# A change to a kernel

A Trainium2 kernel in Tile. Each change is traced through the code before it is run; then its result is given, and at the end why.

## The inputs

From the reference program:

~~~python
kernel_name = 'mk_prb_d1_jaxref_r4_e43d69'
_drawn_inputs = setup_inputs
def setup_inputs(seed: int=0):
    np.random.seed(seed)
    _w = jnp.asarray
    def _L0_attn_setup():
        import jax, jax.numpy as jnp
        import numpy as np
        import math
        D_MODEL = 256
        NUM_HEADS = 16
        D_HEAD = D_MODEL // NUM_HEADS
        N_FREQ = D_HEAD // 2 + 1
        COMPRESSION_RATIO = 0.5
        def _spectral_filter(t, mask):
            tf = jnp.fft.rfft(t, axis=-1)
            tf = tf * mask
            return jnp.fft.irfft(tf, n=t.shape[-1], axis=-1).astype(t.dtype)
        key = jax.random.key(seed)
        k_x, k_qkv, k_out, k_b, k_m = jax.random.split(key, 5)
        B, S = (2, 512)
        x = jax.random.normal(k_x, (B, S, D_MODEL), dtype=jnp.float32)
        w_qkv = jax.random.normal(k_qkv, (D_MODEL, 3 * D_MODEL), dtype=jnp.float32) / math.sqrt(D_MODEL)
        w_out = jax.random.normal(k_out, (D_MODEL, D_MODEL), dtype=jnp.float32) / math.sqrt(D_MODEL)
        b_out = jax.random.normal(k_b, (D_MODEL,), dtype=jnp.float32) * 0.01
        init_logit = math.log(COMPRESSION_RATIO / (1.0 - COMPRESSION_RATIO))
        mask_logits = init_logit + 0.1 * jax.random.normal(k_m, (N_FREQ,), dtype=jnp.float32)
        return {'x': x, 'w_qkv': w_qkv, 'w_out': w_out, 'b_out': b_out, 'mask_logits': mask_logits}
    _L0_attn_in = _L0_attn_setup()
    def _L0_ffn_setup():
        import jax, jax.numpy as jnp
        import numpy as np
        import math
        BETA = 0.9
        THRESHOLD = 1.0
        NUM_STEPS = 5
        ALPHA = 2.0
        @jax.custom_vjp
        def spike_fn(u):
            return (u > 0).astype(u.dtype)
        def _spike_fwd(u):
            return (spike_fn(u), u)
        def _spike_bwd(u, g):
            s = jnp.pi / 2.0 * ALPHA * u
            return (g * (ALPHA / 2.0) / (1.0 + s * s),)
        spike_fn.defvjp(_spike_fwd, _spike_bwd)
        key = jax.random.key(seed)
        k1, k2, k3 = jax.random.split(key, 3)
        n_embd = 256
        x = jax.random.normal(k1, (4, 512, n_embd), dtype=jnp.float32)
        W_fc = jax.random.normal(k2, (4 * n_embd, n_embd), dtype=jnp.float32) / math.sqrt(n_embd)
        W_proj = jax.random.normal(k3, (n_embd, 4 * n_embd), dtype=jnp.float32) / math.sqrt(4 * n_embd)
        return {'x': x, 'W_fc': W_fc, 'W_proj': W_proj}
    _L0_ffn_in = _L0_ffn_setup()
    _d = {'L0_attn_x': _L0_attn_in['x'], 'L0_attn_w_qkv': _L0_attn_in['w_qkv'], 'L0_attn_w_out': _L0_attn_in['w_out'], 'L0_attn_b_out': _L0_attn_in['b_out'], 'L0_attn_mask_logits': _L0_attn_in['mask_logits'], 'L0_ffn_W_fc': _L0_ffn_in['W_fc'], 'L0_ffn_W_proj': _L0_ffn_in['W_proj']}
    _x0 = _d['L0_attn_x']
    _d['L0_attn_x'] = jax.random.normal(jax.random.fold_in(jax.random.key(seed), 1), (2, 2048, 256), dtype=_x0.dtype)
    del _x0
    return _d
def setup_inputs(seed=0):
    import zlib
    import numpy as np
    out = dict(_drawn_inputs(seed))
    spreads = {}
    factors = {'L0_attn_b_out': 7.009, 'L0_attn_mask_logits': 35.705}
    for name, (base, spread) in spreads.items():
        noise = np.random.default_rng([zlib.crc32(name.encode()), seed]).standard_normal(out[name].shape)
        drawn = base * np.exp(spread * noise) if base else spread * noise
        out[name] = jnp.asarray(drawn.astype(out[name].dtype))
    for name, factor in factors.items():
        out[name] = (out[name] * factor).astype(out[name].dtype)
    return out
~~~

## The kernel

This version passes the check below.

~~~python
import math
from collections import deque
from contextlib import ExitStack, contextmanager, nullcontext
import numpy as np
import concourse.bass as bass
import concourse.tile as tile
from concourse import mybir
from concourse.bass import ds
from concourse.masks import make_identity
from concourse._compat import with_exitstack
F32 = mybir.dt.float32
FR = mybir.dt.float32r
I32 = mybir.dt.int32
AF = mybir.ActivationFunctionType
ALU = mybir.AluOpType
AX = mybir.AxisListType
B, S, D = 2, 2048, 256
H, DH = 16, 16
FF = 1024
P = 128
CH = 512
NCHB = S // CH
KT = S // P
NPR = H // 2
HS = S // 2
VW = 3 * DH
BETA, NSTEP = 0.9, 5
EPS = 1e-5
SHIFT = 30.0
PRO = ('0L 0t 0T w 1L', '0q 0Q 1t 0k 1T 0K w 0v 0V 2L 0n 0m w 1q 1Q 2t 1k 2T 1K w 1v 1V 3L 1n 1m w 2q 2Q 3t 2k 3T 2K w 2v 2V w 2n 2m 3k 3K w 3v 3V f 3m u 3q f f 3Q f f 3n f f f f')
RATE = 0.37
@with_exitstack
def block_kernel(ctx: ExitStack, tc: tile.TileContext, x, w_qkv, w_out, b_out, mask_logits, w_fc, w_proj, basis, out):
    nc = tc.nc
    PSUM = bass.MemoryType.PSUM
    xf = x.rearrange("b s d -> (b s) d")
    of = out.rearrange("b s d -> (b s) d")
    qd = tc.dram_tile([B, H, 2 * DH + 2, S], F32, name="qd")
    kd = tc.dram_tile([B, H, 2 * DH, S], F32, name="kd")
    vd = tc.dram_tile([B, NPR, P, KT * 2 * DH], F32, name="vd")
    ad = tc.dram_tile([B, H, S, DH], F32, name="ad")
    xd = tc.dram_tile([B * NCHB, P, 2 * CH], F32, name="xd")
    based = tc.dram_tile([B * S, D], F32, name="based")
    const = ctx.enter_context(tc.tile_pool(name="const", bufs=1))
    run = ctx.enter_context(ExitStack())
    fp = run.enter_context(tc.tile_pool(name="fp", bufs=1))
    ps_a = run.enter_context(tc.tile_pool(name="ps_a", bufs=1, space=PSUM))
    ps_f = run.enter_context(tc.tile_pool(name="ps_f", bufs=1, space=PSUM))
    qp = run.enter_context(tc.tile_pool(name="qp", bufs=2))
    def f32(ap):
        return ap.bitcast(F32)
    def copy(eng, dst, src):
        (nc.scalar.copy if eng is nc.scalar else eng.tensor_copy)(dst, src)
    def split(hi, lo, src, eng):
        copy(eng, hi, src)
        nc.vector.tensor_tensor(lo, src, f32(hi), ALU.subtract)
    def mm3(o, ah, al, bh, bl, first, last):
        nc.tensor.matmul(o, al, bh, start=first, stop=False)
        nc.tensor.matmul(o, ah, bl, start=False, stop=False)
        nc.tensor.matmul(o, ah, bh, start=False, stop=last)
    def bank_fill(name):
        return ps_f.tile([P, 512], F32, tag="f", name=name)
    wq_h = const.tile([P, 2, 3 * D], FR, tag="wq_h", name="wq_h")
    wq_l = const.tile([P, 2, 3 * D], FR, tag="wq_l", name="wq_l")
    wo_h = const.tile([P, 2, D], FR, tag="wo_h", name="wo_h")
    wo_l = const.tile([P, 2, D], FR, tag="wo_l", name="wo_l")
    fc_h = const.tile([P, 2, FF], FR, tag="fc_h", name="fc_h")
    fc_l = const.tile([P, 2, FF], FR, tag="fc_l", name="fc_l")
    pj_h = const.tile([P, 8, D], FR, tag="pj_h", name="pj_h")
    pj_l = const.tile([P, 8, D], FR, tag="pj_l", name="pj_l")
    bo = const.tile([P, D], F32, tag="bo", name="bo")
    near = const.tile([1, 1], I32, tag="near", name="near")
    km = const.tile([H, B], F32, tag="km", name="km")
    ok = const.tile([H, 2 * B + 2], F32, tag="ok", name="ok")
    nhalf = const.tile([P, 4], F32, tag="nhalf", name="nhalf")
    hones = const.tile([P, 2, H], FR, tag="hones", name="hones")
    kss = [const.tile([P, S], FR, tag=f"ks_{i}", name=f"ks_{i}") for i in range(2)]
    vps = [const.tile([P, KT * VW + DH], F32, tag=f"vp_{i}", name=f"vp_{i}") for i in range(2)]
    ident = const.tile([P, P], F32, tag="ident", name="ident")
    kmx = {}
    def load_x(c, wk, queue, bufs):
        t = wk.tile([P, 4, D], F32, tag="x", name=f"x_{c}", bufs=bufs)
        queue.dma_start(t, xf[c * CH:(c + 1) * CH, :].rearrange("(j p) d -> p j d", p=P))
        return t
    def project(c, xt, bank, ev, wk):
        b, cb = divmod(c, NCHB)
        cols = slice(cb * CH, (cb + 1) * CH)
        t_ = {}
        def norm():
            st = wk.tile([P, 4, 6], F32, tag="st", name=f"st_{c}")
            mv = wk.tile([P, 4, 2], F32, tag="mv", name=f"mv_{c}")
            for j in range(4):
                nc.vector.bn_stats(st[:, j, :], xt[:, j, :])
                nc.vector.bn_aggr(mv[:, j, :], st[:, j, :])
            ve = wk.tile([P, 4], F32, tag="ve", name=f"ve_{c}")
            nc.vector.tensor_scalar_add(ve, mv[:, :, 1], EPS)
            rs = wk.tile([P, 4], F32, tag="rs", name=f"rs_{c}")
            nc.gpsimd.tensor_tensor(rs, ve, nhalf, ALU.pow)
            t2 = wk.tile([P, 4], F32, tag="t2", name=f"t2_{c}")
            nc.vector.tensor_mul(t2, rs, rs)
            nc.vector.tensor_mul(t2, t2, ve)
            nc.vector.tensor_scalar(t2, t2, -0.5, 1.5, ALU.mult, ALU.add)
            nc.vector.tensor_mul(rs, rs, t2)
            t_["xn"] = wk.tile([P, 4, D], F32, tag="xn", name=f"xn_{c}")
            for j in range(4):
                nc.vector.tensor_scalar(t_["xn"][:, j, :], xt[:, j, :], mv[:, j, 0:1], rs[:, j:j + 1], ALU.subtract, ALU.mult)
        def turn(o):
            if o == 0:
                t_["xh"] = wk.tile([P, 2, CH], FR, tag="xh", name=f"xh_{c}")
                t_["xl"] = wk.tile([P, 2, CH], FR, tag="xl", name=f"xl_{c}")
            t = bank(f"xt_{c}_{o}")
            for j in range(4):
                nc.tensor.transpose(t[:, j * P:(j + 1) * P], t_["xn"][:, j, o * P:(o + 1) * P], ident)
            xT = xt[:, 2 * o:2 * o + 2, :]
            copy(ev, xT, t.rearrange("p (j d) -> p j d", j=2))
            split(t_["xh"][:, o, :], t_["xl"][:, o, :], xT.rearrange("p j d -> p (j d)"), nc.vector)
            if o == 1:
                nc.sync.dma_start(xd[c], xt.rearrange("p j d -> p (j d)"))
        def q_or_k(w, g):
            col = w * D + g * P
            t = bank(f"qk_{c}_{w}_{g}")
            for o in range(2):
                mm3(t, wq_h[:, o, col:col + P], wq_l[:, o, col:col + P], t_["xh"][:, o, :], t_["xl"][:, o, :], o == 0, o == 1)
            th = wk.tile([P, CH], FR, tag="qh", name=f"qh_{c}_{w}_{g}", bufs=2)
            tl = wk.tile([P, CH], FR, tag="ql", name=f"ql_{c}_{w}_{g}", bufs=2)
            split(th, tl, t, ev)
            dst = (qd, kd)[w][b, 8 * g:8 * g + 8]
            for n, part in enumerate((th, tl)):
                nc.sync.dma_start(dst[:, n * DH:(n + 1) * DH, cols], f32(part))
            sq = t_["sq", w, g] = wk.tile([P, CH], FR, tag=f"sq{2 * w * (ev is nc.scalar) + g}", name=f"sq_{c}_{w}_{g}", bufs=1)
            if ev is nc.scalar:
                nc.scalar.activation(sq, t, AF.Square)
            else:
                nc.vector.tensor_mul(sq, f32(th), f32(th))
        def values_of(u):
            if u == 0:
                t_["v"] = wk.tile([P, NPR, 4, 2 * DH], F32, tag="vst", name=f"vst_{c}")
            vst = t_["v"]
            t = bank(f"v_{c}_{u}").rearrange("p (j d) -> p j d", j=2)
            for j in range(2):
                r = (2 * u + j) * P
                for o in range(2):
                    mm3(t[:, j, :], t_["xh"][:, o, r:r + P], t_["xl"][:, o, r:r + P], wq_h[:, o, 2 * D:], wq_l[:, o, 2 * D:], o == 0, o == 1)
                copy(ev, vst[:, :, 2 * u + j, :], t[:, j, :].rearrange("p (r e) -> p r e", e=2 * DH))
            if u == 1:
                n = 4 * 2 * DH
                nc.sync.dma_start(vd[b, :, :, cb * n:(cb + 1) * n].rearrange("r p n -> p r n"), vst.rearrange("p r j n -> p r (j n)"))
        def norms(w):
            t = bank(f"nps_{c}_{w}")
            for g in range(2):
                nc.tensor.matmul(t[0:H, :], hones[:, g, :], t_["sq", w, g], start=g == 0, stop=g == 1)
            if w == 0:
                nq = wk.tile([H, CH], FR, tag="nq", name=f"nq_{c}", bufs=1)
                nc.vector.tensor_scalar_mul(nq, t[0:H, :], -0.505)
                nc.sync.dma_start(qd[b, :, 2 * DH, cols], f32(nq))
                return
            if cb == 0:
                kmx[b] = const.tile([H, NCHB], F32, tag=f"kmx_{b}", name=f"kmx_{b}")
            nc.vector.reduce_max(kmx[b][:, cb:cb + 1], t[0:H, :], axis=AX.X)
            if cb == NCHB - 1:
                nc.vector.reduce_max(km[:, b:b + 1], kmx[b], axis=AX.X)
                nc.vector.tensor_scalar_mul(km[:, b:b + 1], km[:, b:b + 1], -0.505)
                kr = wk.tile([H, CH], FR, tag="nq", name=f"kr_{b}", bufs=1)
                nc.vector.tensor_copy(kr, km[:, b:b + 1].to_broadcast((H, CH)))
                nc.sync.dma_start(qd[b, :, 2 * DH + 1, :].rearrange("h (g s) -> h g s", g=NCHB), f32(kr).unsqueeze(1).to_broadcast((H, NCHB, CH)))
        return {"L": norm, "t": lambda: turn(0), "T": lambda: turn(1),
                "q": lambda: q_or_k(0, 0), "Q": lambda: q_or_k(0, 1), "k": lambda: q_or_k(1, 0), "K": lambda: q_or_k(1, 1),
                "v": lambda: values_of(0), "V": lambda: values_of(1), "n": lambda: norms(0), "m": lambda: norms(1)}
    done = set()
    later = deque()
    def vector(n):
        while n and later:
            before = next(i for i in reversed(nc.cur_bb.bb.instructions) if i.engine == mybir.EngineType.DVE)
            try:
                with tc.issue_after(before):
                    next(later[0])
                n -= 1
            except StopIteration:
                later.popleft()
    def range_of(wk):
        for n in range(2 * B):
            b, half = divmod(n, 2)
            sh = wk.tile([H, HS], F32, tag=("x", "xn")[half], name=f"sh_{n}")
            nc.sync.dma_start(sh, qd[b, :, 2 * DH, half * HS:(half + 1) * HS])
            yield nc.vector.tensor_reduce(ok[:, n:n + 1], sh, axis=AX.X, op=ALU.min)
        qm, kn = ok[:, 2 * B:2 * B + 1], ok[:, 2 * B + 1:2 * B + 2]
        yield nc.vector.tensor_reduce(qm, ok[:, 0:2 * B], axis=AX.X, op=ALU.min)
        yield nc.vector.tensor_reduce(kn, km, axis=AX.X, op=ALU.min)
        yield nc.vector.tensor_tensor(qm, qm, kn, ALU.add)
        yield nc.vector.tensor_single_scalar(qm, qm, -SHIFT, op=ALU.is_ge)
        yield nc.vector.memset(kn, 1.0)
        t = bank_fill("near")
        nc.tensor.matmul(t[0:1, 0:1], qm, kn, start=True, stop=True)
        yield nc.vector.tensor_copy(near, t[0:1, 0:1])
    def ffn(c, bank, ev):
        xh = fp.tile([P, 2, CH], FR, tag="fxh", name=f"fxh_{c}")
        xl = fp.tile([P, 2, CH], FR, tag="fxl", name=f"fxl_{c}")
        for o in range(2):
            xT = fp.tile([P, CH], F32, tag="r", name=f"xT_{c}_{o}", bufs=2)
            nc.sync.dma_start(xT, xd[c, :, o * CH:(o + 1) * CH])
            split(xh[:, o, :], xl[:, o, :], xT, nc.vector)
        yield
        for u in range(2):
            row = c * CH + u * 256
            xu = fp.tile([P, 2, D], F32, tag="xb", name=f"xb_{c}_{u}", bufs=2)
            nc.sync.dma_start(xu, xf[row:row + 256, :].rearrange("(j p) d -> p j d", p=P))
            for j in range(2):
                nc.gpsimd.tensor_tensor(xu[:, j, :], xu[:, j, :], bo, ALU.add)
            t0 = u * 256
            hh = fp.tile([P, 8, 256], FR, tag="hh", name=f"hh_{c}_{u}")
            hl = fp.tile([P, 8, 256], FR, tag="hl", name=f"hl_{c}_{u}")
            for g in range(4):
                t = bank(f"h_{c}_{u}_{g}").rearrange("p (f t) -> p f t", f=2)
                for f in range(2):
                    col = (2 * g + f) * P
                    for o in range(2):
                        mm3(t[:, f, :], fc_h[:, o, col:col + P], fc_l[:, o, col:col + P],
                            xh[:, o, t0:t0 + 256], xl[:, o, t0:t0 + 256], o == 0, o == 1)
                r = fp.tile([P, 2, 256], F32, tag="r", name=f"r_{c}_{u}_{g}", bufs=2)
                if ev[1] is nc.scalar:
                    nc.scalar.activation(r, t, AF.Relu)
                else:
                    nc.vector.tensor_scalar_max(r, t, 0.0)
                nc.vector.tensor_mul(r, r, r)
                copy(ev[1], hh[:, 2 * g:2 * g + 2, :], r)
                nc.vector.tensor_tensor(hl[:, 2 * g:2 * g + 2, :], r, f32(hh[:, 2 * g:2 * g + 2, :]), ALU.subtract)
                yield
            t = bank(f"y_{c}_{u}").rearrange("p (j d) -> p j d", j=2)
            for j in range(2):
                for f in range(8):
                    mm3(t[:, j, :], hh[:, f, j * P:(j + 1) * P], hl[:, f, j * P:(j + 1) * P],
                        pj_h[:, f, :], pj_l[:, f, :], f == 0, f == 7)
                    if f in (3, 7) and (j, f) != (1, 7):
                        yield
            y = fp.tile([P, 2, D], F32, tag="y", name=f"y_{c}_{u}")
            nc.vector.tensor_copy(y, t)
            n = fp.tile([P, 2, D], F32, tag="n", name=f"n_{c}_{u}")
            cnt = fp.tile([P, 2, D], F32, tag="cnt", name=f"cnt_{c}_{u}")
            un = fp.tile([P, 2, D], F32, tag="un", name=f"un_{c}_{u}")
            def step(y=y, n=n, cnt=cnt, un=un):
                yield nc.vector.scalar_tensor_tensor(un, n, BETA, y, ALU.mult, ALU.subtract)
                yield nc.vector.scalar_tensor_tensor(n, n, -1.0, un, ALU.is_lt, ALU.add)
                yield nc.vector.scalar_tensor_tensor(cnt, n, -1.0, cnt, ALU.is_lt, ALU.add)
            def lif(u=u, row=row, y=y, n=n, cnt=cnt, xu=xu, step=step):
                yield nc.vector.tensor_scalar_mul(n, y, -1.0)
                yield nc.vector.tensor_single_scalar(cnt, n, -1.0, op=ALU.is_lt)
                for _ in range(1, NSTEP):
                    yield from step()
                yield nc.vector.scalar_tensor_tensor(xu, cnt, 1.0 / NSTEP, xu, ALU.mult, ALU.add)
                nc.sync.dma_start(based[row:row + 256, :].rearrange("(j p) d -> p j d", p=P), xu)
                if u == 1:
                    done.add(("ffn", c))
            later.append(lif())
            yield
    units = [(b, half, pr) for b in range(B) for half in range(2) for pr in range(NPR)]
    stacks = {}
    def load_unit(u):
        b, half, pr = units[u]
        qs = qp.tile([P, HS], FR, tag="qs", name=f"qs_{u}")
        ks, vp = kss[u % 2], vps[u % 2]
        for i in range(2):
            h, r = 2 * pr + i, 64 * i
            ks_, qs_, qh = f32(ks), f32(qs), qd[b, h, :, half * HS:(half + 1) * HS]
            nc.sync.dma_start(ks_[r:r + 2 * DH, :], kd[b, h])
            nc.sync.dma_start(ks_[r + 2 * DH:r + 3 * DH, :], kd[b, h, 0:DH])
            nc.sync.dma_start(qs_[r:r + DH, :], qh[0:DH])
            nc.sync.dma_start(qs_[r + DH:r + 3 * DH + 2, :], qh)
        nc.sync.dma_start(vp[:, 0:KT * VW].rearrange("p (k e) -> p k e", e=VW)[:, :, DH:], vd[b, pr].rearrange("p (k e) -> p k e", e=2 * DH))
        stacks[u] = (qs, ks, vp)
    with ExitStack() as pa:
        wp = pa.enter_context(tc.tile_pool(name="wp", bufs=1))
        ps_p = pa.enter_context(tc.tile_pool(name="ps_p", bufs=6, space=PSUM))
        def bank_pro(name):
            return ps_p.tile([P, 512], F32, tag="b", name=name)
        xp = pa.enter_context(tc.tile_pool(name="xp", bufs=2))
        mk = wp.tile([9, 1], F32, tag="mk", name="mk")
        with nc.allow_non_contiguous_dma(reason="a column of nine values"):
            nc.scalar.dma_start(mk, mask_logits.rearrange("(f o) -> f o", o=1))
        bas = wp.tile([P, 2 * P], F32, tag="bas", name="bas")
        nc.scalar.dma_start(bas, basis)
        xs = {0: load_x(0, xp, nc.sync, 3)}
        wqkv = wp.tile([P, 2, 3 * D], F32, tag="wqkv", name="wqkv")
        nc.sync.dma_start(wqkv, w_qkv.rearrange("(o p) c -> p o c", p=P))
        xs[1] = load_x(1, xp, nc.sync, 3)
        wfc = fp.tile([P, 8, D], F32, tag="hh", name="wfc")
        nc.sync.dma_start(wfc, w_fc.rearrange("(o p) d -> p o d", p=P))
        wpj = fp.tile([P, 2, FF], F32, tag="hl", name="wpj")
        nc.sync.dma_start(wpj, w_proj.rearrange("(o p) f -> p o f", p=P))
        for c in range(2, NCHB):
            xs[c] = load_x(c, xp, nc.sync, 3)
        nc.gpsimd.dma_start(bo, b_out.rearrange("(o c) -> o c", o=1).to_broadcast((P, D)))
        make_identity(nc, ident)
        nc.gpsimd.memset(nhalf, -0.5)
        ones_f = wp.tile([P, 2, H], F32, tag="ones_f", name="ones_f")
        nc.gpsimd.memset(ones_f, 1.0)
        for o in range(2):
            nc.gpsimd.affine_select(out=ones_f[:, o, :], in_=ones_f[:, o, :], compare_op=ALU.is_ge, fill=0.0,
                                    base=16 * 8 * o, channel_multiplier=1, pattern=[[-16, H]])
            nc.gpsimd.affine_select(out=ones_f[:, o, :], in_=ones_f[:, o, :], compare_op=ALU.is_ge, fill=0.0,
                                    base=15 - 16 * 8 * o, channel_multiplier=-1, pattern=[[16, H]])
        nc.vector.tensor_copy(hones, ones_f)
        nc.scalar.activation(mk, mk, AF.Exp, scale=-1.0)
        nc.vector.tensor_scalar_add(mk, mk, 1.0)
        nc.vector.reciprocal(mk, mk)
        cps = bank_pro("cps")
        nc.tensor.matmul(cps[:, 0:1], bas[0:9, P:], mk, start=True, stop=True)
        mb = wp.tile([P, P], F32, tag="mb", name="mb")
        mr = wp.tile([P, 1], F32, tag="mr", name="mr")
        nc.vector.tensor_copy(mr, cps[:, 0:1])
        nc.vector.tensor_scalar(mb, bas[:, 0:P], mr, 0.5, ALU.mult, ALU.mult)
        nc.tensor.matmul(cps[:, P:2 * P], mb, bas[:, 0:P], start=True, stop=True)
        cbd = wp.tile([P, P], F32, tag="cbd", name="cbd")
        nc.vector.tensor_copy(cbd, cps[:, P:2 * P])
        split(wq_h[:, :, 2 * D:], wq_l[:, :, 2 * D:], wqkv[:, :, 2 * D:], nc.scalar)
        wT = wp.tile([P, 2, 2 * D], F32, tag="wT", name="wT")
        tv = wT.rearrange("p a b -> p (a b)").rearrange("p (c o d) -> p c o d", c=4, o=2)
        for h in range(2):
            t = bank_pro(f"wt_{h}")
            for cb in range(2):
                for o in range(2):
                    nc.tensor.transpose(t[:, (2 * cb + o) * P:(2 * cb + o + 1) * P], wqkv[:, o, (2 * h + cb) * P:(2 * h + cb + 1) * P], ident)
            nc.scalar.copy(wT[:, h, :], t)
        for o in range(2):
            t = bank_pro(f"wf_{o}")
            for cb in range(4):
                nc.tensor.matmul(t[:, cb * P:(cb + 1) * P], tv[:, cb, o, :], cbd, start=True, stop=True)
            split(wq_h[:, o, 0:2 * D], wq_l[:, o, 0:2 * D], t, nc.scalar)
        def prepare():
            for o in range(2):
                for g in range(2):
                    t = bank_pro(f"fct_{o}_{g}")
                    for f in range(4):
                        nc.tensor.transpose(t[:, f * P:(f + 1) * P], wfc[:, 4 * g + f, o * P:(o + 1) * P], ident)
                    split(fc_h[:, o, g * 512:(g + 1) * 512], fc_l[:, o, g * 512:(g + 1) * 512], t, nc.scalar)
                    yield
            for g in range(4):
                t = bank_pro(f"pjt_{g}")
                for f in range(2):
                    for o in range(2):
                        nc.tensor.transpose(t[:, (2 * f + o) * P:(2 * f + o + 1) * P], wpj[:, o, (2 * g + f) * P:(2 * g + f + 1) * P], ident)
                split(pj_h[:, 2 * g:2 * g + 2, :], pj_l[:, 2 * g:2 * g + 2, :], t.rearrange("p (f d) -> p f d", f=2), nc.scalar)
                yield
        part = {c: project(c, xs[c], bank_pro, nc.scalar, xp) for c in range(NCHB)}
        use = [bank_pro, nc.scalar]
        first, weights = ffn(0, lambda name: use[0](name), use), prepare()
        def take(order):
            for k in order.split():
                if k == "u":
                    load_unit(0)
                elif k in "wf":
                    next(weights if k == "w" else first)
                else:
                    part[int(k[0])].pop(k[1])()
        take(PRO[0])
        for i in range(2):
            nc.gpsimd.memset(f32(kss[i]), 1.0)
            nc.gpsimd.memset(vps[i], 1.0)
        take(PRO[1])
        assert not any(part.values()) and next(weights, None) is None
        use[:] = [bank_fill, nc.vector]
    ps_s = run.enter_context(tc.tile_pool(name="ps_s", bufs=3, space=PSUM))
    def slot(name):
        return ps_s.tile([P, 2, 512], F32, tag="s", name=name)
    halves = []
    def bank_end(name):
        if not halves:
            t = slot(name)
            halves.extend([t[:, 1, :], t[:, 0, :]])
        return halves.pop()
    pp = run.enter_context(tc.tile_pool(name="pp", bufs=5))
    ap_ = run.enter_context(tc.tile_pool(name="ap", bufs=1))
    wk = run.enter_context(tc.tile_pool(name="wk", bufs=1))
    def project_late(c):
        xt = load_x(c, wk, nc.sync, 1)
        yield
        part = project(c, xt, bank_fill, nc.vector, wk)
        for k in "LtTqQnkKmvV":
            part[k]()
            yield
        if c == B * NCHB - 1:
            later.append(range_of(wk))
    parts = {}
    def outp(b, half, bank, tags):
        bts = {}
        def load(g):
            row = b * S + half * HS + g * 256
            bts[g] = fp.tile([P, 2, D], F32, tag=tags[g], name=f"bt_{b}_{half}_{g}")
            nc.sync.dma_start(bts[g], based[row:row + 256, :].rearrange("(j p) d -> p j d", p=P))
        ahead = len(set(tags))
        for g in range(ahead):
            load(g)
        yield
        def product(t, g, o):
            for j in range(2):
                r = (2 * g + j) * P
                ah, al = parts[b, half][o]
                mm3(t[:, j, :], ah[:, r:r + P], al[:, r:r + P], wo_h[:, o, :], wo_l[:, o, :], (o, j) == (0, 0), (o, j) == (1, 1))
        ts = {}
        if ahead == 4:
            for g in range(4):
                ts[g] = bank(f"o_{b}_{half}_{g}").rearrange("p (j d) -> p j d", j=2)
                product(ts[g], g, 0)
            yield
        for g in range(4):
            row = b * S + half * HS + g * 256
            bt = bts[g]
            if ahead == 4:
                t = ts[g]
            else:
                t = bank(f"o_{b}_{half}_{g}").rearrange("p (j d) -> p j d", j=2)
                product(t, g, 0)
            product(t, g, 1)
            nc.vector.tensor_tensor(bt, t, bt, ALU.add)
            nc.sync.dma_start(of[row:row + 256, :].rearrange("(j p) d -> p j d", p=P), bt)
            if g + ahead < 4:
                load(g + ahead)
            yield
    def normalise(b, half, o, at, lt):
        idx = (b * 2 + half) * 2 + o
        ah = ap_.tile([P, HS], FR, tag=f"ah_{o}", name=f"ah_{idx}")
        al = ap_.tile([P, HS], FR, tag=f"al_{o}", name=f"al_{idx}")
        parts.setdefault((b, half), []).append((ah, al))
        for g in range(4):
            c = slice(g * 256, (g + 1) * 256)
            if not ready(idx):
                yield nc.vector.reciprocal(lt[:, c], lt[:, c])
            yield nc.vector.tensor_mul(at[:, c], at[:, c], lt[:, c])
            yield nc.vector.tensor_copy(ah[:, c], at[:, c])
            yield nc.vector.tensor_tensor(al[:, c], at[:, c], f32(ah[:, c]), ALU.subtract)
        done.add(("norm", idx))
    def ready(idx):
        return idx == 7
    behind = []
    @contextmanager
    def in_order(main=True):
        with tc.issue_after(behind[0]) if behind else nullcontext():
            yield
        if main:
            behind[:] = [next(i for i in reversed(nc.cur_bb.bb.instructions) if i.engine == mybir.EngineType.PE)]
    pts = {}
    def scores(s):
        u, kt, c = s // 32, s // 2 % KT, s % 2
        qs, ks, _ = stacks[u]
        t = slot(f"sc_{s}")
        for i in range(2):
            r = 64 * i
            rows = slice(r, r + 3 * DH + 2)
            nc.tensor.matmul(t[:, i, :], ks[rows, kt * P:(kt + 1) * P], qs[rows, c * 512:(c + 1) * 512], start=True, stop=True)
        pt = pp.tile([P, 2, 512], F32, tag="p", name=f"p_{s}")
        nc.scalar.activation(pt, t, AF.Exp)
        pts[s] = pt
    accs = {}
    def values(g):
        u, kt = divmod(g, KT)
        if kt == 0:
            accs[u] = ps_a.tile([P, 512], F32, tag="acc", name=f"acc_{u}")
        vp = stacks[u][2]
        for q in (1, 2, 3, 0):
            c, i = divmod(q, 2)
            c0 = kt * VW + i * 2 * DH
            nc.tensor.matmul(accs[u][32 * q:32 * q + 32, :], vp[:, c0:c0 + 32], pts[2 * g + c][:, i, :],
                             start=kt == 0, stop=kt == KT - 1, tile_position=(0, 32 * q))
        del pts[2 * g], pts[2 * g + 1]
    tiles = {}
    def drain(u):
        b, half, pr = units[u]
        o, m = divmod(pr, 4)
        if m == 0:
            tiles[o] = (ap_.tile([P, HS], F32, tag="at", name=f"at_{u}"), ap_.tile([P, HS], F32, tag="lt", name=f"lt_{u}"))
        at, lt = tiles[o]
        osb = ap_.tile([P, 512], F32, tag="osb", name=f"osb_{u}")
        acc, orc, end = accs.pop(u), osb, u == len(units) - 1
        copy(nc.scalar if end else nc.vector, osb, acc)
        if ready(u // 4):
            orc = ap_.tile([P, 512], F32, tag="orc", name=f"orc_{u}")
            nc.vector.reciprocal(orc, acc if end else osb)
        for q in range(4):
            c, i = divmod(q, 2)
            rows, cols = slice(32 * m + 16 * i, 32 * m + 16 * i + 16), slice(c * 512, (c + 1) * 512)
            v0, l0 = 32 * q + 16 * (1 - i), 32 * q + 16 * i
            (nc.gpsimd if end else nc.sync).dma_start(at[rows, cols], osb[v0:v0 + 16, :])
            nc.sync.dma_start(lt[rows, cols], orc[l0:l0 + 16, :])
        if m == 3:
            later.append(normalise(b, half, o, at, lt))
    queue = [first, ffn(1, bank_fill, (None, nc.vector)), (0, 0), *[project_late(c) for c in range(NCHB, 2 * NCHB)], ffn(2, bank_fill, (None, nc.vector)), ffn(3, bank_fill, (None, nc.vector)), (0, 1),
             ffn(4, bank_fill, (None, nc.vector)), ffn(5, bank_fill, (None, nc.vector)), (1, 0), ffn(6, bank_fill, (None, nc.vector)), ffn(7, bank_fill, (None, nc.vector))]
    started, turn = {id(first)}, {}
    def start(i):
        if i < len(queue) and not isinstance(queue[i], tuple) and id(queue[i]) not in started:
            started.add(id(queue[i]))
            next(queue[i])
    def advance(period):
        while queue:
            at_ = 0
            if isinstance(queue[0], tuple):
                b, half = queue[0]
                i = b * 2 + half
                if {("norm", 2 * i), ("norm", 2 * i + 1), ("ffn", 2 * i), ("ffn", 2 * i + 1)} <= done:
                    queue[0] = outp(b, half, bank_fill, ("bt_0", "bt_1") * 2)
                    started.add(id(queue[0]))
                else:
                    at_ = 1
                    if at_ == len(queue):
                        return
            start(at_)
            j = at_ + 1
            if j < len(queue) and isinstance(queue[j], tuple):
                j += 1
            key = id(queue[at_])
            turn[key] = turn.get(key, 0) + 1
            if j < len(queue) and turn[key] >= (13 if "ffn" in queue[at_].__name__ else 5):
                start(j)
            try:
                next(queue[at_])
                return
            except StopIteration:
                queue.pop(at_)
    load_unit(1)
    wo = fp.tile([P, 2, D], F32, tag="bt_0", name="wo")
    nc.sync.dma_start(wo, w_out.rearrange("(o p) c -> p o c", p=P))
    split(wo_h, wo_l, wo, nc.vector)
    ns = 32 * len(units)
    npd = ns // 2
    turns = [[("s", s) for s in range(4)]]
    credit = 3.0
    for g in range(npd):
        first = g % KT == 0 and g
        credit += RATE
        turns.append([("s", 2 * g + 4), *[("f", g)] * bool(first), ("v", g), ("s", 2 * g + 5)])
        credit -= bool(first)
        while credit >= 1:
            credit -= 1
            turns[-1].append(("f", g))
    for what, n in (t for turn in turns for t in turn):
        if what == "s" and n < ns:
            with in_order():
                scores(n)
        elif what == "f":
            with in_order(False):
                advance(n)
        elif what == "v":
            with in_order():
                values(n)
            if n % KT == KT - 1:
                u = n // KT
                drain(u)
                if u + 2 < len(units):
                    load_unit(u + 2)
            vector(2)
            if n == npd - KT:
                vector(100)
                assert not queue
                last = outp(B - 1, 1, bank_end, ("y", "n", "cnt", "un"))
                next(last)
    next(last)
    while ("norm", 7) not in done:
        vector(1)
    for _ in last:
        pass
    vector(100)
    run.close()
    with tc.If(nc.values_load(near[0:1, 0:1]) < H):
        with ExitStack() as ge:
            gs = ge.enter_context(tc.tile_pool(name="gs", bufs=1))
            gp = ge.enter_context(tc.tile_pool(name="gp", bufs=1, space=PSUM))
            qf, kf = (t.rearrange("b h e s -> (b h) e s") for t in (qd, kd))
            vf, af = vd.rearrange("b r p n -> (b r) p n"), ad.rearrange("b h s e -> (b h) s e")
            with tc.For_i(0, B * NPR, 1) as r:
                vt = gs.tile([P, KT, 2 * DH], F32, tag="vt", name="g_v")
                nc.sync.dma_start(vt, vf[ds(r, 1)].rearrange("r p (k e) -> (r p) k e", e=2 * DH))
                for i in range(2):
                    qs = gs.tile([3 * DH, S], FR, tag="qs", name=f"g_q_{i}")
                    ks = gs.tile([3 * DH, S], FR, tag="ks", name=f"g_k_{i}")
                    for n, (a, c) in enumerate(((0, 0), (0, 1), (1, 0))):
                        rows = slice(n * DH, (n + 1) * DH)
                        nc.sync.dma_start(f32(qs)[rows, :], qf[ds(2 * r + i, 1), a * DH:(a + 1) * DH, :].rearrange("r e s -> (r e) s"))
                        nc.sync.dma_start(f32(ks)[rows, :], kf[ds(2 * r + i, 1), c * DH:(c + 1) * DH, :].rearrange("r e s -> (r e) s"))
                    for t in range(KT):
                        sc = gp.tile([P, S], F32, tag="sc", name=f"g_s_{i}_{t}")
                        for c in range(S // 512):
                            nc.tensor.matmul(sc[:, c * 512:(c + 1) * 512], qs[:, t * P:(t + 1) * P], ks[:, c * 512:(c + 1) * 512], start=True, stop=True)
                        m = gs.tile([P, 2], F32, tag="m", name=f"g_m_{i}_{t}")
                        nc.vector.reduce_max(m[:, 0:1], sc, axis=AX.X)
                        nc.vector.tensor_scalar_mul(m[:, 0:1], m[:, 0:1], -1.0)
                        pt = gs.tile([P, S], F32, tag="pt", name=f"g_p_{i}_{t}")
                        nc.scalar.activation(pt, sc, AF.Exp, bias=m[:, 0:1])
                        nc.vector.reduce_sum(m[:, 1:2], pt, axis=AX.X)
                        nc.vector.reciprocal(m[:, 1:2], m[:, 1:2])
                        pT = gs.tile([P, S], F32, tag="pT", name=f"g_pT_{i}_{t}")
                        for c in range(S // 512):
                            tr = gp.tile([P, 512], F32, tag="tr", name=f"g_tr_{i}_{t}_{c}")
                            for k in range(4):
                                nc.tensor.transpose(tr[:, k * P:(k + 1) * P], pt[:, (4 * c + k) * P:(4 * c + k + 1) * P], ident)
                            nc.vector.tensor_copy(pT[:, c * 512:(c + 1) * 512], tr)
                        o = gp.tile([P, DH], F32, tag="o", name=f"g_o_{i}_{t}")
                        for k in range(KT):
                            nc.tensor.matmul(o, pT[:, k * P:(k + 1) * P], vt[:, k, i * DH:(i + 1) * DH], start=k == 0, stop=k == KT - 1)
                        on = gs.tile([P, DH], F32, tag="on", name=f"g_on_{i}_{t}")
                        nc.vector.tensor_scalar_mul(on, o, m[:, 1:2])
                        nc.sync.dma_start(af[ds(2 * r + i, 1), t * P:(t + 1) * P, :].rearrange("r s e -> (r s) e"), on)
            for b in range(B):
                for t in range(KT):
                    rows = slice(b * S + t * P, b * S + (t + 1) * P)
                    an = gs.tile([P, H, DH], F32, tag="an", name=f"g_an_{b}_{t}")
                    nc.sync.dma_start(an, ad[b, :, t * P:(t + 1) * P, :].rearrange("h s e -> s h e"))
                    bt = gs.tile([P, D], F32, tag="bt", name=f"g_bt_{b}_{t}")
                    nc.sync.dma_start(bt, based[rows, :])
                    tr = gp.tile([P, 512], F32, tag="tr", name=f"g_at_{b}_{t}")
                    ah = gs.tile([P, 2, P], FR, tag="ah", name=f"g_ah_{b}_{t}")
                    al = gs.tile([P, 2, P], FR, tag="al", name=f"g_al_{b}_{t}")
                    for o in range(2):
                        nc.tensor.transpose(tr[:, o * P:(o + 1) * P], an.rearrange("p h e -> p (h e)")[:, o * P:(o + 1) * P], ident)
                    split(ah, al, tr[:, 0:2 * P].rearrange("p (o s) -> p o s", o=2), nc.vector)
                    op = gp.tile([P, D], F32, tag="o", name=f"g_op_{b}_{t}")
                    for o in range(2):
                        mm3(op, ah[:, o, :], al[:, o, :], wo_h[:, o, :], wo_l[:, o, :], o == 0, o == 1)
                    nc.vector.tensor_tensor(bt, op, bt, ALU.add)
                    nc.sync.dma_start(of[rows, :], bt)
_INS = ['L0_attn_x', 'L0_attn_w_qkv', 'L0_attn_w_out', 'L0_attn_b_out', 'L0_attn_mask_logits', 'L0_ffn_W_fc', 'L0_ffn_W_proj']
_OUT = ((B, S, D), 'float32')
def _basis():
    n = np.arange(DH)
    a = np.zeros((DH, DH))
    for r in range(9):
        a[r] = np.cos(2 * np.pi * r * n / DH) * math.sqrt((1 if r in (0, 8) else 2) / DH)
    for r in range(9, 16):
        a[r] = np.sin(2 * np.pi * (r - 8) * n / DH) * math.sqrt(2 / DH)
    out = np.zeros((DH, 8, 8, DH))
    for h in range(8):
        out[:, h, h, :] = a
    sel = np.zeros((P, P))
    for f in range(9):
        sel[f, 8 * f:8 * f + 8] = 1
        if 1 <= f <= 7:
            sel[f, 64 + 8 * f:72 + 8 * f] = 1
    return np.concatenate([out.reshape(P, P), sel], axis=1).astype(np.float32)
def kernel(**inputs):
    import concourse.bacc as _bacc
    from concourse.bass_utils import run_bass_kernel_spmd as _run
    nc = _bacc.Bacc("TRN2", target_bir_lowering=False, num_devices=1)
    arrays, args = {}, []
    for name in _INS:
        a = np.ascontiguousarray(inputs[name])
        arrays[f"in_{name}"] = a
        args.append(nc.dram_tensor(f"in_{name}", a.shape, mybir.dt.from_np(a.dtype), kind="ExternalInput").ap())
    arrays["basis"] = _basis()
    args.append(nc.dram_tensor("basis", (P, 2 * P), F32, kind="ExternalInput").ap())
    args.append(nc.dram_tensor("out_0", _OUT[0], mybir.dt.from_np(np.dtype(_OUT[1])), kind="ExternalOutput").ap())
    with tile.TileContext(nc) as tc:
        block_kernel(tc, *args)
    r = _run(nc, [arrays], core_ids=[0])
    return r.results[0]["out_0"]
~~~

## The check

Each version is built for the chip and then run in the instruction-level simulator with its race detector on. The run must end, and the outputs must be finite and agree with the reference within bounds. A version can fail by a data race, a semaphore race, a deadlock, NaN or inf, wrong values, a read of memory that it has not written, or a refusal by the build. The simulator fills memory that was never written with NaN and refuses most reads of bytes that still belong to an earlier tile. Tile gives a tile its slot at its first write; tiles of one tag take their slots in the order in which the code first writes them, while other ready work may be reordered; a deadlock over slots is found when the kernel is built.

## Change 1, to the kernel above

~~~diff
--- before.py
+++ after.py
@@ -380,52 +380,65 @@
         if c == B * NCHB - 1:
             later.append(range_of(wk))
     parts = {}
-    def outp(b, half, bank, tags):
-        bts = {}
+    def outp(b, half, bank, tags, ahead, add):
+        bts, ts = {}, {}
         def load(g):
             row = b * S + half * HS + g * 256
-            bts[g] = fp.tile([P, 2, D], F32, tag=tags[g], name=f"bt_{b}_{half}_{g}")
+            bts[g] = fp.tile([P, 2, D], F32, tag=tags[g], name=f"bt_{b}_{half}_{g}", bufs=2 if tags[g] == "r" else None)
             nc.sync.dma_start(bts[g], based[row:row + 256, :].rearrange("(j p) d -> p j d", p=P))
-        ahead = len(set(tags))
         for g in range(ahead):
             load(g)
         yield
-        def product(t, g, o):
+        def product(g, o):
+            if o == 0:
+                ts[g] = bank(f"o_{b}_{half}_{g}").rearrange("p (j d) -> p j d", j=2)
             for j in range(2):
                 r = (2 * g + j) * P
                 ah, al = parts[b, half][o]
-                mm3(t[:, j, :], ah[:, r:r + P], al[:, r:r + P], wo_h[:, o, :], wo_l[:, o, :], (o, j) == (0, 0), (o, j) == (1, 1))
-        ts = {}
-        if ahead == 4:
+                mm3(ts[g][:, j, :], ah[:, r:r + P], al[:, r:r + P], wo_h[:, o, :], wo_l[:, o, :], (o, j) == (0, 0), (o, j) == (1, 1))
+        def total(g):
+            row = b * S + half * HS + g * 256
+            if add is nc.gpsimd:
+                t = pp.tile([P, 2, D], F32, tag="p", name=f"oc_{b}_{half}_{g}")
+                nc.scalar.copy(t, ts[g])
+                nc.gpsimd.tensor_tensor(bts[g], t, bts[g], ALU.add)
+            else:
+                nc.vector.tensor_tensor(bts[g], ts[g], bts[g], ALU.add)
+            nc.sync.dma_start(of[row:row + 256, :].rearrange("(j p) d -> p j d", p=P), bts[g])
+        if add is None:
             for g in range(4):
-                ts[g] = bank(f"o_{b}_{half}_{g}").rearrange("p (j d) -> p j d", j=2)
-                product(ts[g], g, 0)
+                product(g, 0)
             yield
+            for g in range(5):
+                if g < 4:
+                    product(g, 1)
+                if g:
+                    total(g - 1)
+                yield
+            return
         for g in range(4):
-            row = b * S + half * HS + g * 256
-            bt = bts[g]
-            if ahead == 4:
-                t = ts[g]
-            else:
-                t = bank(f"o_{b}_{half}_{g}").rearrange("p (j d) -> p j d", j=2)
-                product(t, g, 0)
-            product(t, g, 1)
-            nc.vector.tensor_tensor(bt, t, bt, ALU.add)
-            nc.sync.dma_start(of[row:row + 256, :].rearrange("(j p) d -> p j d", p=P), bt)
+            product(g, 0)
+            product(g, 1)
+            total(g)
             if g + ahead < 4:
                 load(g + ahead)
             yield
     def normalise(b, half, o, at, lt):
         idx = (b * 2 + half) * 2 + o
-        ah = ap_.tile([P, HS], FR, tag=f"ah_{o}", name=f"ah_{idx}")
-        al = ap_.tile([P, HS], FR, tag=f"al_{o}", name=f"al_{idx}")
+        if idx < 6:
+            ah, al = (ap_.tile([P, HS], FR, tag=f"a{t}_{o}", name=f"a{t}_{idx}") for t in "hl")
+        else:
+            ah, al = (wk.tile([P, HS], FR, tag=t, name=f"a_{t}_{idx}") for t in (("xh", "xl"), ("x", "xn"))[o])
         parts.setdefault((b, half), []).append((ah, al))
         for g in range(4):
             c = slice(g * 256, (g + 1) * 256)
             if not ready(idx):
                 yield nc.vector.reciprocal(lt[:, c], lt[:, c])
             yield nc.vector.tensor_mul(at[:, c], at[:, c], lt[:, c])
-            yield nc.vector.tensor_copy(ah[:, c], at[:, c])
+            if ready(idx):
+                nc.scalar.copy(ah[:, c], at[:, c])
+            else:
+                yield nc.vector.tensor_copy(ah[:, c], at[:, c])
             yield nc.vector.tensor_tensor(al[:, c], at[:, c], f32(ah[:, c]), ALU.subtract)
         done.add(("norm", idx))
     def ready(idx):
@@ -478,12 +491,12 @@
             c, i = divmod(q, 2)
             rows, cols = slice(32 * m + 16 * i, 32 * m + 16 * i + 16), slice(c * 512, (c + 1) * 512)
             v0, l0 = 32 * q + 16 * (1 - i), 32 * q + 16 * i
-            (nc.gpsimd if end else nc.sync).dma_start(at[rows, cols], osb[v0:v0 + 16, :])
+            (nc.scalar if end else nc.sync).dma_start(at[rows, cols], osb[v0:v0 + 16, :])
             nc.sync.dma_start(lt[rows, cols], orc[l0:l0 + 16, :])
         if m == 3:
             later.append(normalise(b, half, o, at, lt))
     queue = [first, ffn(1, bank_fill, (None, nc.vector)), (0, 0), *[project_late(c) for c in range(NCHB, 2 * NCHB)], ffn(2, bank_fill, (None, nc.vector)), ffn(3, bank_fill, (None, nc.vector)), (0, 1),
-             ffn(4, bank_fill, (None, nc.vector)), ffn(5, bank_fill, (None, nc.vector)), (1, 0), ffn(6, bank_fill, (None, nc.vector)), ffn(7, bank_fill, (None, nc.vector))]
+             ffn(4, bank_fill, (None, nc.vector)), ffn(5, bank_fill, (None, nc.vector)), ffn(6, bank_fill, (None, nc.vector)), ffn(7, bank_fill, (None, nc.vector))]
     started, turn = {id(first)}, {}
     def start(i):
         if i < len(queue) and not isinstance(queue[i], tuple) and id(queue[i]) not in started:
@@ -496,7 +509,7 @@
                 b, half = queue[0]
                 i = b * 2 + half
                 if {("norm", 2 * i), ("norm", 2 * i + 1), ("ffn", 2 * i), ("ffn", 2 * i + 1)} <= done:
-                    queue[0] = outp(b, half, bank_fill, ("bt_0", "bt_1") * 2)
+                    queue[0] = outp(b, half, bank_fill, ("bt_0", "bt_1") * 2, 2, nc.vector)
                     started.add(id(queue[0]))
                 else:
                     at_ = 1
@@ -546,18 +559,24 @@
                 drain(u)
                 if u + 2 < len(units):
                     load_unit(u + 2)
-            vector(2)
+            if n < npd - 1:
+                vector(2)
             if n == npd - KT:
                 vector(100)
                 assert not queue
-                last = outp(B - 1, 1, bank_end, ("y", "n", "cnt", "un"))
-                next(last)
+                ends = [outp(B - 1, 0, bank_end, ("bt_0", "bt_1", "r", "r"), 4, nc.gpsimd), outp(B - 1, 1, bank_end, ("y", "n", "cnt", "un"), 4, None)]
+                for e in ends:
+                    next(e)
+    for _ in ends[0]:
+        pass
+    last, sums = ends[1], later.pop()
+    assert not [None for g in later for _ in g]
     next(last)
-    while ("norm", 7) not in done:
-        vector(1)
-    for _ in last:
-        pass
-    vector(100)
+    for g in range(4):
+        next(sums)
+        next(sums)
+        next(last)
+    next(last)
     run.close()
     with tc.If(nc.values_load(near[0:1, 0:1]) < H):
         with ExitStack() as ge:
~~~

### Trace

1. The hunks, in order.
 - `outp` gains `ahead` and `add`. Loads may use fp tag "r" (bufs=2). `product` makes its own bank. `total` adds on DVE, or copies PSUM to a pp tile "p" and adds on GpSimd. `add is None` is a lagged schedule.
 - `normalise`: idx 6 takes wk tags "xh"/"xl", and idx 7 takes "x"/"xn". Idx 7 copies on ScalarE without a yield.
 - `drain`: the last `at` DMAs go to `nc.scalar`.
 - `queue` loses (1, 0); the other `outp` call gets 2, `nc.vector`.
 - The last `vector(2)` is skipped. Two `outp`s start at n=496, and the tail is rewritten.

2. Queue. Is `assert not queue` at n = 512-16 = 496 still met? After the prologue 8 yields of ffn 0 remain. Then come 16 for ffn 1, 5 for outp(0,0), 4 x 11 for `project_late`, 6 x 16 for ffn 2 to 7 and 5 for outp(0,1), in all 174. Credit is 3 + 0.37g, so this ends near g = 462. The queue is empty in time.

3. Deferred DVE work. ffn 6 and 7 now run earlier. `nc.vector.tensor_copy(y, t)` of the next half must follow every read of y by the earlier `lif`. Halves are 8 calls apart, about 21 turns, or about 43 steps at `vector(2)`. A `lif` has 15 steps and a full `normalise` has 16, so 31 fit.
 The tighter place is `at`/`lt` (bufs=1). Idx 6 is queued at drain(27), n=447, and drain(28) at n=463 writes the next `at`. Between them lie 16 turns, or 32 steps. The lifs of ffn 7 arrive near g=440 and 462, so few steps stand ahead of idx 6 at 447 and its 16 finish before 463. For idx 5, n=383 to 399, the nearest lif arrives near 376 and is nearly spent by 383. No first write is issued ahead of an old tile's unissued reader.

4. Attention parts of (1,0). The products of outp(1,0) now come after the loop. Who could overwrite its `ah_0`, `al_0`, `ah_1`, `al_1` (idx 4 and 5)? Formerly idx 6 and 7 took these tags. Now `if idx < 6` sends them to wk, so nothing claims those slots. Had they stayed, idx 6 would have waited for readers traced later.

5. The wk tags. "xh" and "xl" were [P,2,CH] FR, 4096 bytes; [P,HS] FR is also 4096. "x" and "xn" were [P,4,D] F32, 4096 bytes, one buffer in wk. Their last users are `project_late(7)` and `range_of`, whose `sh` tiles use both. Both precede ffn 2 to 7 or sit early in `later`, so their readers are traced long before n=447. Each `ah` is written through an FR output by DVE or ScalarE, and `al` by DVE, over all four 256-column chunks. Space does not grow.

6. Loads at n=496. `ends[0]` loads g=0..3 into bt_0, bt_1, r, r; each slot is 2048 bytes, and "r" has exactly two buffers. ffn 7's r tiles are all traced and outp(0,1) is finished. Rows are 2048 + 256g, written to `based` by ffn 4 and 5. `ends[1]` loads into y, n, cnt, un the rows from 3072, written by ffn 6 and 7. `vector(100)` before them empties `later`: the last lif entered near 462 and is long spent. The stores to `based` are therefore traced before the loads.

7. Is `later.pop()` the generator of idx 7? After 496 `later` is empty, since exhausted generators are popped while n remains. At n=511 drain(31) has pr=7, m=3 and appends `normalise` idx 7, and `if n < npd - 1` skips `vector(2)`. `later` holds one item, the pop takes it, and the assert sees an empty deque. Trailing "f" entries call `advance` with an empty queue.

8. `for _ in ends[0]`: each g runs `product(g, 0)`, `product(g, 1)`, `total(g)`; `g + 4 < 4` is false, so no further load occurs. Parts (1,0) hold idx 4 then 5. `total` copies [P,2,256] from PSUM by ScalarE into an SBUF tile of 2048 bytes under tag "p", whose slots hold 4096. The GpSimd add reads `t` and `bts[g]`, both SBUF. The Trainium skill's PSUM page bars GpSimd from PSUM, and no operand is there.

9. The tail by hand. The first `next(last)` runs `product(g, 0)` for g=0..3 on parts (1,1)[0], idx 6, complete. For g=0 the first `next(sums)` appends parts (1,1)[1] and does `tensor_mul`; the second does `nc.scalar.copy` into ah, then the subtraction into al. Then `next(last)` runs `product(0, 1)` on columns 0..255, just written. For g=2: columns 512..767, then `total(1)`. For g=3: `product(3, 1)`, `total(2)`. The final `next(last)` does `total(3)` and yields, so no StopIteration escapes. `sums` never reaches `done.add`, but nothing tests ("norm", 7) any more.

10. PSUM slots and bits. `bank_end` splits each "s" slot of two banks. ends[0] takes slots A and B, ends[1] takes C and D. With three buffers D reuses an earlier slot, whose ScalarE reads were all traced in `ends[0]`. These copies need "p" slots, freed by `values` matmuls traced before them. No wait points forward.
 Each bank sees `first` only at (o,j) = (0,0). By the PSUM page of the Trainium skill that clears the bank's bits. j=1 then overwrites its own columns without start, and o=1 accumulates in both halves. Delaying o=1 is safe because the four banks differ and no other start enters them.
 ScalarE reading one bank while TensorE writes its sibling is no collision. DVE `total(g - 1)` also reads another bank than `product(g, 1)`.

11. `drain` at the end: `copy(nc.scalar, osb, acc)` produces osb, and four `nc.scalar.dma_start` read it. A DMA from ACT is legal HWDGE, SBUF to SBUF, same dtype. Is `tensor_mul` on `at` ordered after those DMAs? Each writes a slice of the `at` tile, so a tracked read-after-write waits on its completion. `at` rows 96 to 127 are covered as before.

12. Reuse in `r`/bts: GpSimd writes `bts[g]` in place, then the sync DMA stores it, a tracked dependence. `bufs=None` for the other tags asks for the pool's default; that it is accepted rests on the usual default of the argument, a small doubt. The guard reads `based` and rewrites `of` after `run.close()`, as DRAM tiles and an output with tracked accesses.

13. Weighing. No fault was found. The riskiest new access is idx 7's `ah`/`al` in wk "x"/"xn" alongside the delayed reads of idx 4 and 5. It closes with `if idx < 6` and with the two `next(sums)` before each `next(last)`. The remaining doubts are builder handling of `bufs=None` and slot scheduling in the tail. The forecast is that the version passes.

Verdict before the run: it passes the check (chance of passing: 89 in 100).

### Result

The version passed the check.

## Why change 1 passed

A near version deadlocked:

~~~text
DeadlockException: Deadlock detected!
Tile ah_6_10985 (needed by I-11003, InstTensorCopy from kernel.py::439) is waiting for a slot of tag 'ah_0' of pool 'ap' (bufs=1); all of that tag's slots are held by ah_4_8052.
Tile at_28_11285 (needed by I-11291, InstDMACopy from kernel.py::492) is waiting for a slot of tag 'at' of pool 'ap' (bufs=1); all of that tag's slots are held by at_24_9833.
Tile lt_28_11286 (needed by I-11292, InstDMACopy from kernel.py::493) is waiting for a slot of tag 'lt' of pool 'ap' (bufs=1); all of that tag's slots are held by lt_24_9834.
[cut]
~~~

From that version to this one:

~~~diff
--- before.py
+++ after.py
@@ -426,6 +426,8 @@
     def normalise(b, half, o, at, lt):
         idx = (b * 2 + half) * 2 + o
-        ah = ap_.tile([P, HS], FR, tag=f"ah_{o}", name=f"ah_{idx}")
-        al = ap_.tile([P, HS], FR, tag=f"al_{o}", name=f"al_{idx}")
+        if idx < 6:
+            ah, al = (ap_.tile([P, HS], FR, tag=f"a{t}_{o}", name=f"a{t}_{idx}") for t in "hl")
+        else:
+            ah, al = (wk.tile([P, HS], FR, tag=t, name=f"a_{t}_{idx}") for t in (("xh", "xl"), ("x", "xn"))[o])
         parts.setdefault((b, half), []).append((ah, al))
         for g in range(4):
~~~

The riskiest edit moves the products of `outp(B - 1, 0, ...)` behind the whole attention loop, while `normalise` for idx 6 still runs inside it, from n=447. The matmuls reading `ah_4` are therefore traced later than the first write of `ah_6`. The near version took both from tag `ah_0` (bufs=1), and its message shows `ah_6` waiting for the slot held by `ah_4`. Without `ah_6`, idx 6 cannot finish reading `at_24` and `lt_24`, so the DMAs of `drain(28)` wait too, as the message lists.

The rest of the ring is cut; from the code it is likely that `osb` and `acc`, each a single buffer, stop later units' values. The late products cannot overtake, since `bank_end` takes "s" slots behind every score tile.

The passing version has `if idx < 6`, and otherwise `wk.tile` with tags "xh", "xl", "x" and "xn". Their earlier users, `project_late` and `range_of`, are traced before n=447, so no reader is still to come. Each new tile fills the 4096-byte slot exactly. The older kernel was protected by (1, 0) in `queue`, which issued those products during the loop.

The deciding rule is that Tile releases a slot only after every access to its tile; the message shows the effect, a slot of `ah_0` still held by `ah_4`.

The trace in hindsight. The forecast was right. Step 4 decided it: with `if idx < 6` nothing claims the slots of idx 4 and 5, and it predicted that idx 6 "would have waited for readers traced later", which the near version's message confirms for `ah_6` and `ah_4`. Step 5 closed the new wk slots. 174 calls ending near g = 462, drains at 447 and 463, 15 and 16 steps, and two `next(sums)` per chunk all recount. Step 12 rested on a guess that `bufs=None` means the pool's default; the build accepted it. Step 13's doubt about slot scheduling in the tail is settled for the build and the simulator; a chip was not run.

To carry over. When a consumer is postponed past a loop, check every single-buffer tag it reads for a next tile first written inside that loop, and confirm that any borrowed tag has its last old reader traced earlier.
